# A change to a kernel

A Trainium2 kernel in raw Bass. Each change is traced through the code before it is run; then its result is given, and at the end why.

## The inputs

The reference program's inputs, by name, type and shape:

~~~text
r_ds_input: float32 [2048, 13]
r_sp_input: int32 [2048, 26]
L0_rec_emb_tables: float32 [26, 12500, 32]
L0_rec_lin_tables: float32 [26, 12500, 1]
L0_rec_lin_w: float32 [1, 13]
L0_rec_lin_b: float32 [1]
L0_rec_w1: float32 [256, 45]
L0_rec_b1: float32 [256]
L0_rec_w2: float32 [128, 256]
L0_rec_b2: float32 [128]
L0_rec_fw: float32 [1, 128]
L0_rec_fb: float32 [1]
~~~

## The kernel

This version passes the check below. Lines that stand in the diff are not repeated here, as marked.

~~~python
import concourse.bass as bass
from concourse import mybir
from contextlib import ExitStack
def build_deep_fm(nc, dense_rows, sparse, cols, table, tabs, w1x, w2t, b2c, fwc, wlx, out):
    fp32 = mybir.dt.float32
    bf16 = mybir.dt.bfloat16
    fp16 = mybir.dt.float16
    f32r = mybir.dt.float32r
    i32 = mybir.dt.int32
    ALU = mybir.AluOpType
    ACT = mybir.ActivationFunctionType
    AX = mybir.AxisListType
    P = 128
    X, B = w1x.shape[0], dense_rows.shape[1]
    TILES = B // P
    F = sparse.shape[1] // TILES
    CATS = table.shape[0] // F
    W = table.shape[1]
    E = W - 1
    H1 = w1x.shape[1]
# ... lines 21 to 72 stand in the diff
            return ctx.enter_context(nc.sbuf_tensor(name, shape, dt))
        def pb(name, shape, dt=fp32):
            return ctx.enter_context(nc.psum_tensor(name, shape, dt))
        def sem(name):
            return ctx.enter_context(nc.semaphore(name))
        field_base = sb("field_base", [P, F], i32)
        idx_raw = sb("idx_raw", [P, TILES * F], i32)
        idx_wrap = sb("idx_wrap", [P, TILES * F], i32)
        row_idx = sb("row_idx", [P, TILES * F], i32)
        rows = [sb(f"rows{k}", [P, GMAX * W]) for k in range(RING)]
        squares = sb("squares", [P, GMAX * E])
        sums = sb("sums", [P, TILES + 1, V])
# ... lines 85 to 112 stand in the diff
        b2_sb = sb("b2_sb", [H2, 1])
        fw_sb = sb("fw_sb", [H2, 1])
        wl_sb = sb("wl_sb", [X, 1])
        h1 = sb("h1", [P, HC, N])
# ... lines 117 to 130 stand in the diff
        stage_in = sem("stage_in")
        first_in = [sem(f"first_in{c}") for c in range(CHUNKS)]
        codes_out = sem("codes_out")
        codes_in = [sem(f"codes_in{k}") for k in range(3)]
# ... lines 135 to 144 stand in the diff
        key_copied = sem("key_copied")
# ... lines 146 to 156 stand in the diff
        reduced = sem("reduced")
        folded = sem("folded")
        sums_squared = sem("sums_squared")
        lin_copied = sem("lin_copied")
        x_made = sem("x_made")
        h1_done = sem("h1_done")
        h1_made = sem("h1_made")
        h2_done = sem("h2_done")
        h2_made = sem("h2_made")
        y_done = sem("y_done")
        y_made = sem("y_made")
        stored = [sem(f"stored{k}") for k in range(2)]
        block = ctx.enter_context(nc.Block())
        @block.sync
        def _(sp):
            sp.dma_start(idx_raw[:, :], sparse).then_inc(idx_in, 16)
# ... lines 173 to 180 stand in the diff
            sp.dma_start(b2_sb[:, :], b2c).then_inc(weights_in, 16)
            sp.dma_start(fw_sb[:, :], fwc).then_inc(weights_in, 16)
            sp.dma_start(wl_sb[:, :], wlx).then_inc(weights_in, 16)
# ... lines 184 to 199 stand in the diff
                c = slice(BLOCK[m] * N + COLS[m].start, BLOCK[m] * N + COLS[m].stop)
                sp.dma_start(out[c, :].rearrange("n o -> o n"), y[:, m % 2, COLS[m]]).then_inc(stored[m % 2], 16)
            sp.wait_ge(stored[0], 16 * 3)
            sp.wait_ge(stored[1], 16 * 2)
# ... lines 204 to 212 stand in the diff
                               base=0, pattern=[[-1, P]], channel_multiplier=1).then_inc(made_ident, 1)
            for t in range(TILES):
                if t < 2:
                    pool.wait_ge(idx_set, t + 1)
                if t >= RING:
                    pool.wait_ge(reduced, 2 * (t - RING + 1))
                pool.nop(nofuse=True)
                for g in range(GF[t]):
                    at = t * F + F - GF[t] + g
                    pool.indirect_dma_start(
                        out=rows[t % RING][:, g * W:(g + 1) * W], out_offset=None, in_=table[:, :],
                        in_offset=bass.IndirectOffsetOnAxis(ap=row_idx[:, at:at + 1], axis=0),
                    ).then_inc(gathered_end if t == LAST and g >= SPLIT else gathered[t % RING], 16)
        @block.vector
        def _(dve):
            def table_rows(step, t0, t1):
                c = slice(t0 * F, t1 * F)
                nc.vector.tensor_scalar(idx_wrap[:, c], idx_raw[:, c], 0, CATS, ALU.is_lt,
                                        ALU.mult).then_inc(idx_step, 1)
                dve.wait_ge(idx_step, step + 1)
                nc.vector.scalar_tensor_tensor(idx_wrap[:, c], idx_raw[:, c], CATS - 1, idx_wrap[:, c], ALU.min,
                                               ALU.add).then_inc(idx_step, 1)
                dve.wait_ge(idx_step, step + 2)
# ... lines 236 to 241 stand in the diff
                else:
                    dve.wait_ge(key_copied, j)
                for k in range(k0, k1):
                    g = j * CHUNKS + k
                    if g >= SLOTS:
                        dve.wait_ge(gates_used, g - SLOTS + 1)
                    nc.vector.tensor_scalar(gates[:, g % SLOTS, :], bank_a[:, :], key_of[:, k:k + 1], None,
# ... lines 249 to 275 stand in the diff
                dve.wait_ge(squared, at + 1)
                nc.vector.tensor_reduce(sums[:, at, SQ], squares[:, f0 * E:f1 * E]
                                        .rearrange("p (f e) -> p e f", e=E), AX.X, ALU.add).then_inc(reduced, 1)
            def make_x(m):
                w = COLS[m]
                c = slice(BLOCK[m] * N + w.start, BLOCK[m] * N + w.stop)
                dve.wait_ge(sums_squared, m + 1)
                nc.vector.tensor_tensor(xT[SUM, c], sum_sq[SUM, w], TOTAL[m][SQ, w], ALU.subtract).then_inc(x_made, 1)
            dve.wait_ge(idx_in, 16)
            dve.wait_ge(made_ids, 1)
            table_rows(0, 0, 1)
            dve.wait_ge(made_ident, 2)
            nc.vector.tensor_copy(ident16[:, :], ident[:, :]).then_inc(consts_made, 1)
            dve.wait_ge(cols_in, 16)
            nc.vector.tensor_scalar(col_wrap[:, :], col_raw[:, :], 0, CATS, ALU.is_lt, ALU.mult).then_inc(col_step, 1)
            dve.wait_ge(col_step, 1)
            nc.vector.scalar_tensor_tensor(col_wrap[:, :], col_raw[:, :], CATS - 1, col_wrap[:, :], ALU.min,
                                           ALU.add).then_inc(col_step, 1)
            dve.wait_ge(col_step, 2)
            nc.vector.tensor_scalar(col_raw[:, :], col_wrap[:, :], 0, None, ALU.max).then_inc(col_step, 1)
            dve.wait_ge(col_step, 3)
# ... lines 297 to 309 stand in the diff
            nc.vector.tensor_copy(minus_key[:, :], key_i[:, 1, :]).then_inc(consts_made, 1)
            nc.vector.memset(one[:, :], 1.0).then_inc(consts_made, 1)
            dve.wait_ge(consts_made, 4)
            for k in range(CHUNKS):
                low_piece(0, k, k + 1)
# ... lines 315 to 361 stand in the diff
            sum_rows(LAST, LAST + 1, SPLIT, GF[LAST])
            make_x(BLOCKS)
# ... lines 364 to 378 stand in the diff
                g = j * CHUNKS + DVE_GATES + k
                act.wait_ge(distance_made, j * ACT_GATES + k + 1)
                if g >= SLOTS:
                    act.wait_ge(gates_used, g - SLOTS + 1)
                nc.scalar.activation(gates[:, g % SLOTS, :], distance[:, k, :], ACT.Relu, bias=one[:, 0:1],
                                     scale=-1.0).then_inc(act_gates, 1)
            def make_gates(j, k0, k1):
                act.wait_ge(act_gates, (j - 1) * ACT_GATES + k1)
                for k in range(k0, k1):
# ... lines 388 to 401 stand in the diff
                nc.scalar.activation(
# ... lines 403 to 408 stand in the diff
                act.wait_ge(folded, m + 1)
                nc.scalar.activation(sum_sq[SUM, w], TOTAL[m][SUM, w], ACT.Square).then_inc(sums_squared, 1)
                nc.scalar.copy(xT[LIN, c], TOTAL[m][LIN, w]).then_inc(lin_copied, 1)
            def relu1(m, c):
                w = COLS[m]
                act.wait_ge(h1_done, m * HC + c + 1)
                nc.scalar.activation(h1[:, c, w], (H1A, H1B)[c][m][:, w], ACT.Relu).then_inc(h1_made, 1)
            def relu2(m):
                w = COLS[m]
                act.wait_ge(h2_done, m + 1)
                nc.scalar.activation(h2[:, w], H2P[m][:, w], ACT.Relu, bias=b2_sb[:, 0:1]).then_inc(h2_made, 1)
            def sigmoid(m):
                w = COLS[m]
                act.wait_ge(y_done, m + 1)
                if m >= 2:
                    act.wait_ge(stored[m % 2], 16 * (m // 2))
                nc.scalar.activation(y[:, m % 2, w], YP[m][0:1, w], ACT.Sigmoid).then_inc(y_made, 1)
            for c in range(CHUNKS):
                act.wait_ge(first_in[c], 16)
                if c == DVE_GATES:
                    act.wait_ge(consts_made, 4)
                    act.wait_ge(key_spread, 2)
                if c >= DVE_GATES:
                    measure(0, c - DVE_GATES)
                high_piece(0, c, c + 1)
                if c >= DVE_GATES:
                    clip(0, c - DVE_GATES)
# ... lines 436 to 539 stand in the diff
            def layer2(m):
                w = COLS[m]
                pe.wait_ge(h1_made, m * HC + HC)
                for k in range(HC):
                    last = nc.tensor.matmul(H2P[m][:, w], w2_sb[:, k, :], h1[:, k, w], start=(k == 0), stop=(k == HC - 1))
                last.then_inc(h2_done, 1)
            def layer3(m):
                w = COLS[m]
                c = slice(BLOCK[m] * N + w.start, BLOCK[m] * N + w.stop)
# ... lines 549 to 599 stand in the diff
            layer3(4)
def kernel(r_ds_input, r_sp_input, L0_rec_emb_tables, L0_rec_lin_tables, L0_rec_lin_w, L0_rec_lin_b,
           L0_rec_w1, L0_rec_b1, L0_rec_w2, L0_rec_b2, L0_rec_fw, L0_rec_fb):
    import numpy as np
    import concourse.bacc as bacc
    from concourse.bass_utils import run_bass_kernel_spmd
    ds, sp, emb, lin, lin_w, lin_b, w1, b1, w2, b2, fw, fb = (np.asarray(a) for a in (
        r_ds_input, r_sp_input, L0_rec_emb_tables, L0_rec_lin_tables, L0_rec_lin_w, L0_rec_lin_b,
        L0_rec_w1, L0_rec_b1, L0_rec_w2, L0_rec_b2, L0_rec_fw, L0_rec_fb))
# ... lines 609 to 626 stand in the diff
        "cols": np.ascontiguousarray(sp[:, :M].T).reshape(M * (B // P), P),
        "table": both.reshape(F * C, E + 1),
        "tabs": by_lo(both[:M]),
        "w1x": np.concatenate([np.zeros((E, H1), w1.dtype), w1.T[:E], zero, w1.T[E:], b1.reshape(1, H1), zero], axis=0),
        "w2t": np.ascontiguousarray(w2.T),
        "b2c": b2.reshape(H2, 1),
        "fwc": fw.reshape(H2, 1),
        "wlx": np.concatenate([np.zeros((2 * E, 1), w1.dtype), one, lin_w.T, lin_b.reshape(1, 1), fb.reshape(1, 1)], axis=0),
    }
    nc = bacc.Bacc("TRN2", target_bir_lowering=False, num_devices=1)
    aps = [nc.dram_tensor(n, a.shape, mybir.dt.from_np(a.dtype), kind="ExternalInput").ap()
           for n, a in arrays.items()]
    out = nc.dram_tensor("out", (ds.shape[0], 1), mybir.dt.float32, kind="ExternalOutput").ap()
    build_deep_fm(nc, *aps, out)
    return run_bass_kernel_spmd(nc, [arrays], core_ids=[0]).results[0]["out"]
~~~

## The check

Each version is built for the chip and then run in the instruction-level simulator with its race detector on. The run must end, and the outputs must be finite and agree with the reference within bounds. A version can fail by a data race, a semaphore race, a deadlock, NaN or inf, wrong values, a read of memory that it has not written, or a refusal by the build. The simulator fills memory that was never written with NaN and refuses most reads of bytes that still belong to an earlier tile. The race detector takes semaphore waits and drains, with what follows from them, as order. Queue order serves between TensorE's matmuls and transposes, except in the row-tile case below; on another engine it does not order a compute instruction's write after an earlier compute instruction's read, whatever the distance. It also counts as data races, when nothing orders them, two engines on one PSUM bank and 32-partition quadrant, reads included; two matmuls from different row tiles of one tiling mode into one bank and quadrant; and two Pool instructions in which different Q7 cores both read or both write the same 16 partitions, the cores being counted from each operand's start partition. A wait on an engine's compute instruction covers its earlier compute instructions. Most reads of SBUF or PSUM bytes last written under another tensor's name are refused, padding included.

## Change 1, to the kernel above

~~~diff
--- before.py
+++ after.py
@@ -21,52 +21,54 @@
     H2 = w2t.shape[1]
     HC = H1 // P
     MMF = tabs.shape[0]
-    J, PARTS, CW, CHUNKS = 11, 3, 11, 9
-    M = J * CW + 1
-    TW = CHUNKS * PARTS * M
+    J, CHUNKS = 14, 7
+    CS = J * W
+    TW = CHUNKS * CS
     assert tabs.shape[2] == TW
     TB = 4
     N = TB * P
     BLOCKS = TILES // TB
-    PEF = [MMF - 1, MMF - 1, MMF, MMF]
+    PEF = [MMF - 1, MMF - 1, MMF - 1, MMF]
     GF = [F - PEF[t // TB] for t in range(TILES)]
     GMAX = max(GF)
     SQ, SUM, BOTH = slice(0, E), slice(E, 2 * E), slice(E, E + W)
     LIN = slice(2 * E, 2 * E + 1)
     V = E + W
-    RING = 3
-    SLOTS = 18
+    RING = 4
+    SLOTS = 3 * CHUNKS
     R = MMF * TILES
-    DVE_GATES = 4
+    DVE_GATES = 3
     ACT_GATES = CHUNKS - DVE_GATES
+    FIRST_DVE = 2
     FIRST_ACT = 2
-    PIECES = 3
-    PC = CHUNKS // PIECES
-    CS = PARTS * M
+    PIECE = [0, 3, 5, CHUNKS]
+    PIECES = len(PIECE) - 1
     def casts_until(f, k):
-        return k + 1 if f == 0 else CHUNKS + (f - 1) * PIECES + k // PC + 1
-    KEY, SUB = range(2)
+        return k + 1 if f == 0 else CHUNKS + (f - 1) * PIECES + sum(k >= c for c in PIECE)
+    MUL, SHIFT = 293, 12
+    assert all(h * MUL >> SHIFT == h // J for h in range(J * CHUNKS))
     JOBS = [(f, b) for f in range(MMF) for b in range(BLOCKS) if f < PEF[b]]
     NJ = len(JOBS)
+    PAIRS = 2 * NJ
+    CANDS = 3
     FIRST_OF = [min(j for j, (g, b) in enumerate(JOBS) if g == f) for f in range(MMF)]
     LAST_OF = [JOBS.index((PEF[b] - 1, b)) for b in range(BLOCKS)]
     CASTS = {FIRST_OF[f - 1] + g: (f, g) for f in range(1, MMF) for g in range(PIECES)}
-    TILE_AT = {2 * t + 2: t for t in range(11)}
-    TILE_AT[23], TILE_AT[24], TILE_AT[25] = 11, 12, 13
+    TILE_AT = {2 * t + 2: t for t in range(12)}
+    TILE_AT[26], TILE_AT[27], TILE_AT[28] = 12, 13, 14
     LAST = TILES - 1
     SPLIT = GF[LAST] - 3
     def gathered_until(t):
         return 16 * sum(GF[u] for u in range(t % RING, t + 1, RING))
-    F1, F2, L1A, L1B, L2, L3 = range(6)
-    A0, A1 = LAST_OF[0] + 2, LAST_OF[0] + 3
-    STEPS = {(A0, 0): (0, F1), (A0, 2): (0, F2), (A0, 5): (0, L1A), (A0, 7): (0, L1B),
-             (A1, 0): (0, L2), (A1, 2): (0, L3), (A1, 4): (1, F1), (A1, 6): (1, F2),
-             (A1 + 1, 0): (1, L1A), (A1 + 1, 2): (1, L1B), (A1 + 1, 4): (1, L2), (A1 + 1, 6): (1, L3),
-             (NJ - 1, 6): (2, F1), (NJ - 1, 8): (2, F2)}
-    assert A1 + 1 == NJ - 2
+    def codes_until(j):
+        return 16 * (j // 3 + (j % 3 > 0))
+    TURN, L1A, L1B, L2, L3 = range(5)
+    AT = {(0, 3): TURN, (1, 5): L1A, (2, 1): L1B, (2, 6): L2, (3, 4): L3}
+    HIDDEN = {LAST_OF[m] + 2: m for m in range(BLOCKS - 1)}
+    assert len(HIDDEN) == BLOCKS - 1 and max(HIDDEN) == NJ - 1
     COLS = [slice(0, N)] * 3 + [slice(0, N - P), slice(N - P, N)]
     BLOCK = [0, 1, 2, 3, 3]
-    codes_dram = nc.dram_tensor("codes_dram", (2, R, P), fp16).ap()
+    codes_dram = nc.dram_tensor("codes_dram", (R, P), fp16).ap()
     ctx = ExitStack()
     with ctx:
         def sb(name, shape, dt=fp32):
@@ -85,28 +87,29 @@
         col_raw = sb("col_raw", [R, P], i32)
         col_wrap = sb("col_wrap", [R, P], i32)
         col_hi = sb("col_hi", [R, P], i32)
-        col_chunk = sb("col_chunk", [R, P], i32)
-        col_code = sb("col_code", [R, 2, P], fp16)
-        codes = [sb(f"codes{k}", [P, 2, N], fp16) for k in range(3)]
+        col_code = sb("col_code", [R, P], fp16)
+        codes = [sb(f"codes{k}", [P, N], fp16) for k in range(3)]
         distance = sb("distance", [P, ACT_GATES, N], bf16)
         gates = sb("gates", [P, SLOTS, N], f32r)
         key_i = sb("key_i", [P, 2, CHUNKS], i32)
         key_of = sb("key_of", [P, CHUNKS])
         minus_key = sb("minus_key", [P, CHUNKS])
         one = sb("one", [P, 1])
-        part_i = sb("part_i", [P, 1], i32)
-        sub_i = sb("sub_i", [P, 1], i32)
-        sub_id = sb("sub_id", [P, 1])
         stage = sb("stage", [P, TW])
-        high = [sb(f"high{k}", [P, CHUNKS, PARTS, M], f32r) for k in range(2)]
-        low = [sb(f"low{k}", [P, CHUNKS, PARTS, M], f32r) for k in range(2)]
-        acc = sb("acc", [M, BLOCKS, PARTS, N])
-        sq_acc = sb("sq_acc", [M, BLOCKS, PARTS, N])
+        high = [sb(f"high{k}", [P, CHUNKS, CS], f32r) for k in range(2)]
+        low = [sb(f"low{k}", [P, CHUNKS, CS], f32r) for k in range(2)]
+        sub_hi = sb("sub_hi", [P, TILES * MMF], i32)
+        sub_work = sb("sub_work", [P, TILES * MMF], i32)
+        sub_of = sb("sub_of", [P, TILES * MMF])
+        sub_i = sb("sub_i", [P, J], i32)
+        sub_id = sb("sub_id", [P, J])
+        mask = sb("mask", [P, TILES, MMF, J], fp16)
+        masked = [sb(f"masked{k}", [P, 2, CS]) for k in range(2)]
+        picks = sb("picks", [P, TILES, MMF, W])
+        pick_sq = sb("pick_sq", [P, TB, MMF, E])
+        pick_sums = sb("pick_sums", [P, TILES, V])
         ident = sb("ident", [P, P])
         ident16 = sb("ident16", [P, P], fp16)
-        fold = sb("fold", [P, PARTS, V])
-        fold_sq = sb("fold_sq", [P, PARTS, E + 1])
-        fold_part = sb("fold_part", [P, CW])
         xT = sb("xT", [X, B])
         w1_sb = sb("w1_sb", [X, H1])
         w2_sb = sb("w2_sb", [P, HC, H2])
@@ -117,14 +120,15 @@
         h2 = sb("h2", [P, N])
         sum_sq = sb("sum_sq", [2 * E, N])
         y = sb("y", [1, 2, N])
-        cand = [pb(f"cand{k}", [P, PARTS, N]) for k in range(2)]
+        cand = [pb(f"cand{k}", [P, 2, N]) for k in range(CANDS)]
         bank_a = pb("bank_a", [P, N])
         bank_b = pb("bank_b", [P, N])
-        TOTAL = [bank_b, bank_b, bank_b, bank_a, cand[0][:, 1, :]]
-        H1A = [bank_b, bank_b, cand[0][:, 0, :], cand[1][:, 0, :], cand[1][:, 0, :]]
-        H1B = [bank_b, bank_b, cand[0][:, 1, :], cand[1][:, 1, :], cand[1][:, 1, :]]
-        H2P = [bank_b, bank_b, cand[0][:, 2, :], cand[1][:, 2, :], cand[1][:, 2, :]]
-        YP = [bank_b, bank_b, bank_b, cand[0][:, 0, :], cand[0][:, 2, :]]
+        end = [cand[(PAIRS + k) % CANDS] for k in range(CANDS)]
+        TOTAL = [bank_b, bank_b, bank_b, bank_a, bank_b]
+        H1A = [bank_b, bank_b, bank_b, end[0][:, 0, :], end[2][:, 0, :]]
+        H1B = [bank_b, bank_b, bank_b, end[0][:, 1, :], end[2][:, 1, :]]
+        H2P = [bank_b, bank_b, bank_b, end[1][:, 0, :], end[0][:, 0, :]]
+        YP = [bank_b, bank_b, bank_b, end[1][:, 1, :], bank_a]
         idx_in = sem("idx_in")
         cols_in = sem("cols_in")
         weights_in = sem("weights_in")
@@ -135,10 +139,11 @@
         made_ids = sem("made_ids")
         made_ident = sem("made_ident")
         consts_made = sem("consts_made")
-        fold_step = sem("fold_step")
         idx_step = sem("idx_step")
         idx_set = sem("idx_set")
         col_step = sem("col_step")
+        sub_step = sem("sub_step")
+        x_rest_made = sem("x_rest_made")
         high_made = sem("high_made")
         low_made = sem("low_made")
         key_spread = sem("key_spread")
@@ -146,11 +151,12 @@
         distance_made = sem("distance_made")
         dve_gates = sem("dve_gates")
         act_gates = sem("act_gates")
+        half_matched = sem("half_matched")
         gates_used = sem("gates_used")
         picked = sem("picked")
-        summed = sem("summed")
-        picked_squared = sem("picked_squared")
-        sq_summed = sem("sq_summed")
+        pick_summed = sem("pick_summed")
+        picks_squared = sem("picks_squared")
+        picks_reduced = sem("picks_reduced")
         gathered = [sem(f"gathered{k}") for k in range(RING)]
         gathered_end = sem("gathered_end")
         squared = sem("squared")
@@ -173,8 +179,8 @@
             sp.dma_start(col_raw[:, :], cols).then_inc(cols_in, 16)
             for c in range(CHUNKS):
                 sp.dma_start(stage[:, c * CS:(c + 1) * CS], tabs[0, :, c * CS:(c + 1) * CS]).then_inc(first_in[c], 16)
-            sp.wait_ge(col_step, 9)
-            sp.dma_start(codes_dram.rearrange("q r p -> r q p"), col_code[:, :, :]).then_inc(codes_out, 16)
+            sp.wait_ge(col_step, 7)
+            sp.dma_start(codes_dram, col_code[:, :]).then_inc(codes_out, 16)
             sp.dma_start(xT[V:X, :], dense_rows).then_inc(weights_in, 16)
             sp.dma_start(w1_sb[:, :], w1x).then_inc(weights_in, 16)
             sp.dma_start(w2_sb[:, :, :], w2t.rearrange("(c p) n -> p c n", p=P)).then_inc(weights_in, 16)
@@ -184,16 +190,16 @@
             sp.wait_ge(codes_out, 16)
             def load_codes(j):
                 f, b = JOBS[j]
-                src = codes_dram[:, f * TILES + b * TB:f * TILES + (b + 1) * TB, :].rearrange("q t p -> q (t p)")
-                sp.dma_start(codes[j % 3][:, :, :], src.unsqueeze(0).broadcast_to([P, 2, N])
-                             ).then_inc(codes_in[j % 3], 16)
-            for j in range(3):
+                src = codes_dram[f * TILES + b * TB:f * TILES + (b + 1) * TB, :].rearrange("t p -> (t p)")
+                sp.dma_start(codes[j % 3][:, :], src.unsqueeze(0).broadcast_to([P, N])).then_inc(codes_in[j % 3], 16)
+            for j in range(1, 4):
                 load_codes(j)
             for f in range(1, MMF):
                 sp.wait_ge(low_made, casts_until(f - 1, CHUNKS - 1))
                 sp.dma_start(stage[:, :], tabs[f, :, :]).then_inc(stage_in, 16)
-                for j in range(FIRST_OF[f - 1] + 3, min(FIRST_OF[f] + 3, NJ)):
-                    sp.wait_ge(picked, j - 2)
+                for j in range(FIRST_OF[f - 1] + 4, min(FIRST_OF[f] + 4, NJ)):
+                    sp.wait_ge(distance_made, (j - 2) * ACT_GATES)
+                    sp.wait_ge(key_copied, j - 3)
                     load_codes(j)
             for m in range(BLOCKS + 1):
                 sp.wait_ge(y_made, m + 1)
@@ -204,9 +210,9 @@
         @block.gpsimd
         def _(pool):
             pool.iota(field_base[:, :], pattern=[[CATS, F]], base=0, channel_multiplier=0).then_inc(made_ids, 1)
-            pool.iota(part_i[:, :], pattern=[[0, 1]], base=0, channel_multiplier=1).then_inc(made_ids, 1)
             pool.iota(key_i[:, 0, :], pattern=[[P, CHUNKS]], base=0, channel_multiplier=1).then_inc(made_ids, 1)
             pool.iota(key_i[:, 1, :], pattern=[[-P, CHUNKS]], base=0, channel_multiplier=-1).then_inc(made_ids, 1)
+            pool.iota(sub_i[:, :], pattern=[[1, J]], base=0, channel_multiplier=0).then_inc(made_ids, 1)
             pool.memset(ident[:, :], 0.0).then_inc(made_ident, 1)
             pool.wait_ge(made_ident, 1)
             pool.affine_select(out=ident[:, :], in_=ident[:, :], compare_op=ALU.not_equal, fill=1.0,
@@ -236,6 +242,25 @@
                 nc.vector.scalar_tensor_tensor(
                     row_idx[:, c].rearrange("p (t f) -> p t f", f=F), idx_wrap[:, c].rearrange("p (t f) -> p t f", f=F),
                     0, field_base[:, :].unsqueeze(1).broadcast_to([P, t1 - t0, F]), ALU.max, ALU.add).then_inc(idx_set, 1)
+            def make_masks():
+                nc.vector.tensor_scalar(sub_hi[:, :].rearrange("p (t f) -> p t f", f=MMF),
+                                        idx_wrap[:, :].rearrange("p (t f) -> p t f", f=F)[:, :, 0:MMF], 0, None,
+                                        ALU.max).then_inc(sub_step, 1)
+                dve.wait_ge(sub_step, 1)
+                nc.vector.tensor_scalar(sub_hi[:, :], sub_hi[:, :], 7, None, ALU.arith_shift_right).then_inc(sub_step, 1)
+                dve.wait_ge(sub_step, 2)
+                nc.vector.tensor_scalar(sub_work[:, :], sub_hi[:, :], MUL, None, ALU.mult).then_inc(sub_step, 1)
+                dve.wait_ge(sub_step, 3)
+                nc.vector.tensor_scalar(sub_work[:, :], sub_work[:, :], SHIFT, None,
+                                        ALU.arith_shift_right).then_inc(sub_step, 1)
+                dve.wait_ge(sub_step, 4)
+                nc.vector.scalar_tensor_tensor(sub_of[:, :], sub_work[:, :], -J, sub_hi[:, :], ALU.mult,
+                                               ALU.add).then_inc(sub_step, 1)
+                dve.wait_ge(sub_step, 5)
+                nc.vector.tensor_tensor(mask[:, :, :, :].rearrange("p t f s -> p (t f) s"),
+                                        sub_of[:, :].unsqueeze(2).broadcast_to([P, TILES * MMF, J]),
+                                        sub_id[:, :].unsqueeze(1).broadcast_to([P, TILES * MMF, J]),
+                                        ALU.is_equal).then_inc(sub_step, 1)
             def make_gates(j, k0, k1):
                 if j == 0:
                     dve.wait_ge(key_spread, 1)
@@ -249,27 +274,38 @@
                                             ALU.is_equal).then_inc(dve_gates, 1)
             def low_piece(f, c0, c1):
                 dve.wait_ge(high_made, casts_until(f, c1 - 1))
-                nc.vector.tensor_tensor(low[f % 2][:, c0:c1, :, :].rearrange("p c q m -> p (c q m)"),
+                nc.vector.tensor_tensor(low[f % 2][:, c0:c1, :].rearrange("p c m -> p (c m)"),
                                         stage[:, c0 * CS:c1 * CS],
-                                        high[f % 2][:, c0:c1, :, :].rearrange("p c q m -> p (c q m)"),
+                                        high[f % 2][:, c0:c1, :].rearrange("p c m -> p (c m)"),
                                         ALU.subtract).then_inc(low_made, 1)
-            def pick(j):
+            def pick(j, h):
                 f, b = JOBS[j]
-                into = acc[:, b, :, :] if f == 0 else cand[j % 2][0:M, :, :]
-                dve.wait_ge(gates_used, (j + 1) * CHUNKS)
-                nc.vector.scalar_tensor_tensor(
-                    into, codes[j % 3][0:M, SUB, :].unsqueeze(1).broadcast_to([M, PARTS, N]), sub_id[0:M, 0:1],
-                    cand[j % 2][0:M, :, :], ALU.is_equal, ALU.mult).then_inc(picked, 1)
-                if f > 0:
-                    dve.wait_ge(picked, j + 1)
-                    nc.vector.tensor_tensor(acc[:, b, :, :], acc[:, b, :, :], cand[j % 2][0:M, :, :],
-                                            ALU.add).then_inc(summed, 1)
-            def add_squares(j):
-                f, b = JOBS[j]
-                dve.wait_ge(picked_squared, j + 1)
-                if f > 0:
-                    nc.vector.tensor_tensor(sq_acc[:, b, :, :], sq_acc[:, b, :, :], cand[j % 2][0:M, :, :],
-                                            ALU.add).then_inc(sq_summed, 1)
+                p = 2 * j + h
+                t = b * TB + 2 * h
+                if h == 0:
+                    dve.wait_ge(half_matched, j + 1)
+                else:
+                    dve.wait_ge(gates_used, (j + 1) * CHUNKS)
+                if p >= 2:
+                    dve.wait_ge(pick_summed, p - 1)
+                nc.vector.tensor_tensor(masked[p % 2][:, :, :].rearrange("p t (s w) -> p t s w", w=W),
+                                        cand[p % CANDS][:, :, 0:CS].rearrange("p t (s w) -> p t s w", w=W),
+                                        mask[:, t:t + 2, f, :].unsqueeze(3).broadcast_to([P, 2, J, W]),
+                                        ALU.mult).then_inc(picked, 1)
+                dve.wait_ge(picked, p + 1)
+                nc.vector.tensor_reduce(picks[:, t:t + 2, f, :],
+                                        masked[p % 2][:, :, :].rearrange("p t (s w) -> p t w s", w=W),
+                                        AX.X, ALU.add).then_inc(pick_summed, 1)
+            def sum_picks(b):
+                c = slice(b * TB, (b + 1) * TB)
+                dve.wait_ge(pick_summed, 2 * (LAST_OF[b] + 1))
+                nc.vector.tensor_reduce(pick_sums[:, c, BOTH], picks[:, c, 0:PEF[b], :].rearrange("p t f w -> p t w f"),
+                                        AX.X, ALU.add).then_inc(picks_reduced, 1)
+            def sum_pick_squares(b):
+                dve.wait_ge(picks_squared, b + 1)
+                nc.vector.tensor_reduce(pick_sums[:, b * TB:(b + 1) * TB, SQ],
+                                        pick_sq[:, :, 0:PEF[b], :].rearrange("p t f e -> p t e f"),
+                                        AX.X, ALU.add).then_inc(picks_reduced, 1)
             def sum_rows(t, at, f0, f1):
                 nc.vector.tensor_reduce(sums[:, at, BOTH], rows[t % RING][:, f0 * W:f1 * W]
                                         .rearrange("p (f w) -> p w f", w=W), AX.X, ALU.add).then_inc(reduced, 1)
@@ -297,13 +333,11 @@
             nc.vector.tensor_scalar(col_hi[:, :], col_raw[:, :], 7, None, ALU.arith_shift_right).then_inc(col_step, 1)
             nc.vector.tensor_scalar(col_wrap[:, :], col_raw[:, :], P - 1, None, ALU.bitwise_and).then_inc(col_step, 1)
             dve.wait_ge(col_step, 5)
-            nc.vector.tensor_scalar(col_raw[:, :], col_hi[:, :], 373, None, ALU.mult).then_inc(col_step, 1)
+            nc.vector.tensor_scalar(col_hi[:, :], col_hi[:, :], MUL, None, ALU.mult).then_inc(col_step, 1)
             dve.wait_ge(col_step, 6)
-            nc.vector.tensor_scalar(col_chunk[:, :], col_raw[:, :], 12, None, ALU.arith_shift_right).then_inc(col_step, 1)
+            nc.vector.tensor_scalar(col_raw[:, :], col_hi[:, :], SHIFT, None, ALU.arith_shift_right).then_inc(col_step, 1)
             dve.wait_ge(col_step, 7)
-            nc.vector.scalar_tensor_tensor(col_code[:, KEY, :], col_chunk[:, :], P, col_wrap[:, :], ALU.mult,
-                                           ALU.add).then_inc(col_step, 1)
-            nc.vector.scalar_tensor_tensor(col_code[:, SUB, :], col_chunk[:, :], -J, col_hi[:, :], ALU.mult,
+            nc.vector.scalar_tensor_tensor(col_code[:, :], col_raw[:, :], P, col_wrap[:, :], ALU.mult,
                                            ALU.add).then_inc(col_step, 1)
             dve.wait_ge(made_ids, 4)
             nc.vector.tensor_copy(key_of[:, :], key_i[:, 0, :]).then_inc(consts_made, 1)
@@ -315,47 +349,36 @@
                 if k < DVE_GATES:
                     make_gates(0, k, k + 1)
             table_rows(2, 1, TILES)
-            nc.vector.tensor_scalar(sub_i[:, :], part_i[:, :], 373, None, ALU.mult).then_inc(consts_made, 1)
+            nc.vector.tensor_copy(sub_id[:, :], sub_i[:, :]).then_inc(consts_made, 1)
             dve.wait_ge(consts_made, 5)
-            nc.vector.tensor_scalar(sub_i[:, :], sub_i[:, :], 12, None, ALU.arith_shift_right).then_inc(consts_made, 1)
-            dve.wait_ge(consts_made, 6)
-            nc.vector.tensor_copy(sub_id[:, :], sub_i[:, :]).then_inc(consts_made, 1)
+            make_masks()
             make_gates(1, 0, DVE_GATES)
-            nc.vector.memset(fold[:, :, :], 0.0).then_inc(fold_step, 1)
-            nc.vector.memset(fold_sq[:, :, :], 0.0).then_inc(fold_step, 1)
-            nc.vector.tensor_reduce(fold_part[:, :], ident[:, 0:J * CW].rearrange("p (s j) -> p j s", j=CW), AX.X,
-                                    ALU.add).then_inc(fold_step, 1)
-            dve.wait_ge(fold_step, 3)
-            for q in range(PARTS):
-                nc.vector.tensor_copy(fold[:, q, E + q * CW:E + (q + 1) * CW], fold_part[:, :]).then_inc(fold_step, 1)
-                nc.vector.tensor_copy(fold_sq[:, q, q * CW:(q + 1) * CW], fold_part[:, :]).then_inc(fold_step, 1)
-            nc.vector.memset(xT[SQ, :], 0.0).then_inc(fold_step, 1)
+            nc.vector.memset(xT[SQ, :], 0.0).then_inc(x_rest_made, 1)
             dve.wait_ge(weights_in, 16 * 6)
-            nc.vector.tensor_scalar(w1_sb[SUM, :], w1_sb[SUM, :], 0.5, None, ALU.mult).then_inc(fold_step, 1)
-            dve.wait_ge(consts_made, 7)
+            nc.vector.tensor_scalar(w1_sb[SUM, :], w1_sb[SUM, :], 0.5, None, ALU.mult).then_inc(x_rest_made, 1)
+            dve.wait_ge(sub_step, 6)
             for j in range(NJ):
-                pick(j)
+                pick(j, 0)
+                if j - 1 in LAST_OF:
+                    sum_pick_squares(LAST_OF.index(j - 1))
                 if j + 2 < NJ:
-                    make_gates(j + 2, 0, 2)
-                add_squares(j)
+                    make_gates(j + 2, 0, FIRST_DVE)
+                pick(j, 1)
+                if j + 1 in HIDDEN:
+                    make_x(HIDDEN[j + 1])
+                if j in LAST_OF:
+                    sum_picks(LAST_OF.index(j))
                 if j + 2 < NJ:
-                    make_gates(j + 2, 2, DVE_GATES)
+                    make_gates(j + 2, FIRST_DVE, DVE_GATES)
                 if j in CASTS:
                     f, g = CASTS[j]
-                    low_piece(f, g * PC, (g + 1) * PC)
-                if j == NJ - 1:
-                    make_x(2)
+                    low_piece(f, PIECE[g], PIECE[g + 1])
                 if j in TILE_AT:
                     t = TILE_AT[j]
                     dve.wait_ge(gathered[t % RING], gathered_until(t))
                     sum_rows(t, t, 0, GF[t])
-                if j == A0 - 1:
-                    make_x(0)
-                if j == A1 - 1:
-                    make_x(1)
-            dve.wait_ge(gathered[(LAST - 1) % RING], gathered_until(LAST - 1))
-            sum_rows(LAST - 1, LAST - 1, 0, GF[LAST - 1])
-            make_x(3)
+            sum_pick_squares(BLOCKS - 1)
+            make_x(BLOCKS - 1)
             dve.wait_ge(gathered[LAST % RING], gathered_until(LAST) - 16 * (GF[LAST] - SPLIT))
             sum_rows(LAST, LAST, 0, SPLIT)
             dve.wait_ge(gathered_end, 16 * (GF[LAST] - SPLIT))
@@ -364,15 +387,15 @@
         @block.scalar
         def _(act):
             def high_piece(f, c0, c1):
-                nc.scalar.copy(high[f % 2][:, c0:c1, :, :].rearrange("p c q m -> p (c q m)"),
+                nc.scalar.copy(high[f % 2][:, c0:c1, :].rearrange("p c m -> p (c m)"),
                                stage[:, c0 * CS:c1 * CS]).then_inc(high_made, 1)
             def copy_keys(j):
-                act.wait_ge(codes_in[j % 3], 16 * (j // 3 + 1))
+                act.wait_ge(codes_in[j % 3], codes_until(j))
                 act.wait_ge(dve_gates, j * DVE_GATES)
-                nc.scalar.copy(bank_a[:, :], codes[j % 3][:, KEY, :]).then_inc(key_copied, 1)
+                nc.scalar.copy(bank_a[:, :], codes[j % 3][:, :]).then_inc(key_copied, 1)
             def measure(j, k):
                 c = DVE_GATES + k
-                keys = bank_b[:, :] if j == 0 else codes[j % 3][:, KEY, :]
+                keys = bank_b[:, :] if j == 0 else codes[j % 3][:, :]
                 nc.scalar.activation(distance[:, k, :], keys, ACT.Square,
                                      bias=minus_key[:, c:c + 1]).then_inc(distance_made, 1)
             def clip(j, k):
@@ -388,14 +411,12 @@
                     measure(j, k)
                 for k in range(k0, k1):
                     clip(j, k)
-            def square_picked(j):
-                f, b = JOBS[j]
-                if f == 0:
-                    act.wait_ge(picked, j + 1)
-                    nc.scalar.activation(sq_acc[:, b, :, :], acc[:, b, :, :], ACT.Square).then_inc(picked_squared, 1)
-                else:
-                    act.wait_ge(summed, j + 1 - BLOCKS)
-                    nc.scalar.activation(cand[j % 2][0:M, :, :], cand[j % 2][0:M, :, :], ACT.Square).then_inc(picked_squared, 1)
+            def square_picks(b):
+                act.wait_ge(pick_summed, 2 * (LAST_OF[b] + 1))
+                if b >= 1:
+                    act.wait_ge(picks_reduced, 2 * b)
+                nc.scalar.activation(pick_sq[:, :, 0:PEF[b], :], picks[:, b * TB:(b + 1) * TB, 0:PEF[b], 0:E],
+                                     ACT.Square).then_inc(picks_squared, 1)
             def square_rows(t, at, f0, f1):
                 if at >= 1:
                     act.wait_ge(reduced, 2 * at)
@@ -403,6 +424,9 @@
                     squares[:, f0 * E:f1 * E].rearrange("p (f e) -> p f e", e=E),
                     rows[t % RING][:, f0 * W:f1 * W].rearrange("p (f w) -> p f w", w=W)[:, :, 0:E],
                     ACT.Square).then_inc(squared, 1)
+            def square_tile(t):
+                act.wait_ge(gathered[t % RING], gathered_until(t))
+                square_rows(t, t, 0, GF[t])
             def square_sums(m):
                 w = COLS[m]
                 c = slice(BLOCK[m] * N + w.start, BLOCK[m] * N + w.stop)
@@ -436,104 +460,77 @@
             copy_keys(1)
             make_gates(1, 0, ACT_GATES)
             act.wait_ge(weights_in, 16 * 6)
-            def square_tile(t):
-                act.wait_ge(gathered[t % RING], gathered_until(t))
-                square_rows(t, t, 0, GF[t])
             for j in range(NJ):
-                if j == A0:
-                    relu1(0, 1)
                 if j + 2 < NJ:
                     copy_keys(j + 2)
                     make_gates(j + 2, 0, FIRST_ACT)
-                if j == A1:
-                    relu1(1, 0)
-                square_picked(j)
-                if j == A0:
-                    relu2(0)
-                if j == A1:
-                    relu1(1, 1)
+                if j in HIDDEN:
+                    square_sums(HIDDEN[j])
+                if j - 1 in LAST_OF:
+                    square_picks(LAST_OF.index(j - 1))
                 if j + 2 < NJ:
                     make_gates(j + 2, FIRST_ACT, ACT_GATES)
+                if j in HIDDEN:
+                    relu1(HIDDEN[j], 0)
                 if j in CASTS:
                     f, g = CASTS[j]
                     if g == 0:
                         act.wait_ge(stage_in, 16 * f)
                         if f >= 2:
                             act.wait_ge(gates_used, FIRST_OF[f - 1] * CHUNKS)
-                    high_piece(f, g * PC, (g + 1) * PC)
-                if j == A0 - 1:
-                    square_sums(0)
-                if j == A0:
-                    sigmoid(0)
-                if j == A1:
-                    relu2(1)
+                    high_piece(f, PIECE[g], PIECE[g + 1])
+                if j in HIDDEN:
+                    relu1(HIDDEN[j], 1)
+                    relu2(HIDDEN[j])
+                    sigmoid(HIDDEN[j])
                 if j in TILE_AT:
                     square_tile(TILE_AT[j])
-                if j == A0 - 1:
-                    relu1(0, 0)
-                if j == A0:
-                    square_sums(1)
-                if j == A1:
-                    sigmoid(1)
-            square_sums(2)
-            relu1(2, 0)
-            relu1(2, 1)
-            relu2(2)
-            sigmoid(2)
-            square_tile(LAST - 1)
-            square_sums(3)
-            relu1(3, 0)
-            relu1(3, 1)
-            relu2(3)
-            sigmoid(3)
-            act.wait_ge(gathered[LAST % RING], gathered_until(LAST) - 16 * (GF[LAST] - SPLIT))
-            square_rows(LAST, LAST, 0, SPLIT)
-            act.wait_ge(gathered_end, 16 * (GF[LAST] - SPLIT))
-            square_rows(LAST, LAST + 1, SPLIT, GF[LAST])
-            square_sums(4)
-            relu1(4, 0)
-            relu1(4, 1)
-            relu2(4)
-            sigmoid(4)
+            square_picks(BLOCKS - 1)
+            for m in (BLOCKS - 1, BLOCKS):
+                if m == BLOCKS:
+                    act.wait_ge(gathered[LAST % RING], gathered_until(LAST) - 16 * (GF[LAST] - SPLIT))
+                    square_rows(LAST, LAST, 0, SPLIT)
+                    act.wait_ge(gathered_end, 16 * (GF[LAST] - SPLIT))
+                    square_rows(LAST, LAST + 1, SPLIT, GF[LAST])
+                square_sums(m)
+                relu1(m, 0)
+                relu1(m, 1)
+                relu2(m)
+                sigmoid(m)
         @block.tensor
         def _(pe):
-            def chunk(j, k):
+            def chunk(j, i, k):
                 f, b = JOBS[j]
                 g = j * CHUNKS + k
-                if k < DVE_GATES:
-                    pe.wait_ge(dve_gates, j * DVE_GATES + k + 1)
-                else:
-                    pe.wait_ge(act_gates, j * ACT_GATES + (k - DVE_GATES) + 1)
-                if j == FIRST_OF[f] and (f == 0 or k % PC == 0):
-                    pe.wait_ge(low_made, casts_until(f, k))
-                for q in range(PARTS):
-                    for s, part in enumerate((high, low)):
-                        last = nc.tensor.matmul(cand[j % 2][0:M, q, :], part[f % 2][:, k, q, :], gates[:, g % SLOTS, :],
-                                                start=(k == 0 and s == 0), stop=(k == CHUNKS - 1 and s == 1))
-                last.then_inc(gates_used, 1)
-            def fold_sums(m):
-                b, w = BLOCK[m], COLS[m]
-                pe.wait_ge(summed, LAST_OF[b] + 1 - BLOCKS)
-                for q in range(PARTS):
-                    nc.tensor.matmul(TOTAL[m][0:V, w], fold[0:M, q, :], acc[:, b, q, w], start=(q == 0), stop=False)
-            def fold_squares(m):
-                b, w = BLOCK[m], COLS[m]
-                pe.wait_ge(sq_summed, LAST_OF[b] + 1 - BLOCKS)
-                for q in range(PARTS):
-                    nc.tensor.matmul(TOTAL[m][SQ, w], fold_sq[0:M, q, 0:E], sq_acc[:, b, q, w], start=False, stop=False)
-            def turn_sums(m, tiles):
-                for at in tiles:
-                    t = min(at, LAST) % TB
+                if i == 0:
+                    if k < DVE_GATES:
+                        pe.wait_ge(dve_gates, j * DVE_GATES + k + 1)
+                    else:
+                        pe.wait_ge(act_gates, j * ACT_GATES + (k - DVE_GATES) + 1)
+                    if j == FIRST_OF[f] and (f == 0 or k in PIECE):
+                        pe.wait_ge(low_made, casts_until(f, k))
+                to = cand[(2 * j + i // 2) % CANDS][:, i % 2, 0:CS]
+                gate = gates[:, g % SLOTS, i * P:(i + 1) * P]
+                nc.tensor.matmul(to, gate, high[f % 2][:, k, :], start=(k == 0), stop=False)
+                last = nc.tensor.matmul(to, gate, low[f % 2][:, k, :], start=False, stop=(k == CHUNKS - 1))
+                if i == TB - 1:
+                    last.then_inc(gates_used, 1)
+                elif i == 1 and k == CHUNKS - 1:
+                    last.then_inc(half_matched, 1)
+            def turn(m, t, parts):
+                c = slice(t % TB * P, (t % TB + 1) * P)
+                nc.tensor.matmul(TOTAL[m][0:V, c], pick_sums[:, t, :], ident[:, :], start=True, stop=False)
+                for at in parts:
                     pe.wait_ge(reduced, 2 * at + 2)
-                    last = nc.tensor.matmul(TOTAL[m][0:V, t * P:(t + 1) * P], sums[:, at, :], ident[:, :],
-                                            start=False, stop=(at == tiles[-1]))
-                last.then_inc(folded, 1)
+                    last = nc.tensor.matmul(TOTAL[m][0:V, c], sums[:, at, :], ident[:, :], start=False,
+                                            stop=(at == parts[-1]))
+                return last
             def layer1(m, k):
                 w = COLS[m]
                 c = slice(BLOCK[m] * N + w.start, BLOCK[m] * N + w.stop)
                 pe.wait_ge(lin_copied, m + 1)
                 pe.wait_ge(x_made, m + 1)
-                if k == 1 and m < 2:
+                if k == 1 and m < BLOCKS - 1:
                     pe.wait_ge(h1_made, m * HC + 1)
                 nc.tensor.matmul((H1A, H1B)[k][m][:, w], w1_sb[:, k * P:(k + 1) * P], xT[:, c], start=True,
                                  stop=True).then_inc(h1_done, 1)
@@ -549,51 +546,52 @@
                 pe.wait_ge(h2_made, m + 1)
                 nc.tensor.matmul(YP[m][0:1, w], wl_sb[:, :], xT[:, c], start=True, stop=False)
                 nc.tensor.matmul(YP[m][0:1, w], fw_sb[:, :], h2[:, w], start=False, stop=True).then_inc(y_done, 1)
+            def turn_block(m):
+                pe.wait_ge(y_made, m)
+                pe.wait_ge(picks_reduced, 2 * m + 2)
+                for t in range(m * TB, (m + 1) * TB):
+                    last = turn(m, t, [t])
+                last.then_inc(folded, 1)
             pe.wait_ge(consts_made, 1)
-            pe.wait_ge(col_step, 9)
+            pe.wait_ge(col_step, 8)
             for bank in (bank_a, bank_b):
                 for t in range(TB):
                     last = nc.tensor.matmul(bank[:, t * P:(t + 1) * P], ident16[0:TB, t:t + 1].broadcast_to([TB, P]),
-                                            col_code[0:TB, KEY, :], start=True, stop=True)
+                                            col_code[0:TB, :], start=True, stop=True)
                 last.then_inc(key_spread, 1)
-            for j in range(NJ):
-                if 2 <= j < BLOCKS + 2:
-                    pe.wait_ge(picked, j - 1)
-                elif j >= BLOCKS + 2:
-                    pe.wait_ge(sq_summed, j - 1 - BLOCKS)
-                for k in range(CHUNKS):
-                    chunk(j, k)
-                    if (j, k) in STEPS:
-                        m, step = STEPS[j, k]
-                        if step == F1:
-                            pe.wait_ge(y_made, m)
-                            fold_sums(m)
-                        elif step == F2:
-                            fold_squares(m)
-                            turn_sums(m, range(m * TB, (m + 1) * TB))
-                        elif step == L2:
-                            layer2(m)
-                        elif step == L3:
-                            layer3(m)
-                        else:
-                            layer1(m, step - L1A)
-                if j == 0:
-                    pe.wait_ge(weights_in, 16 * 6)
-                    pe.wait_ge(fold_step, 11)
-            layer1(2, 0)
-            layer1(2, 1)
-            fold_sums(3)
-            layer2(2)
-            fold_squares(3)
-            layer3(2)
-            turn_sums(3, range(LAST - 3, LAST))
-            fold_sums(4)
-            fold_squares(4)
+            for k in range(CHUNKS):
+                for i in range(TB):
+                    chunk(0, i, k)
+            pe.wait_ge(weights_in, 16 * 6)
+            pe.wait_ge(x_rest_made, 2)
+            for j in range(1, NJ):
+                for i in range(TB):
+                    p = 2 * j + i // 2
+                    if i % 2 == 0 and p >= CANDS:
+                        pe.wait_ge(picked, p - CANDS + 1)
+                    for k in range(CHUNKS):
+                        chunk(j, i, k)
+                        if j in HIDDEN and (i, k) in AT:
+                            m, step = HIDDEN[j], AT[i, k]
+                            if step == TURN:
+                                turn_block(m)
+                            elif step == L2:
+                                layer2(m)
+                            elif step == L3:
+                                layer3(m)
+                            else:
+                                layer1(m, step - L1A)
+            pe.wait_ge(picked, PAIRS)
+            pe.wait_ge(picks_reduced, 2 * BLOCKS)
+            for t in range(LAST - 3, LAST):
+                last = turn(BLOCKS - 1, t, [t])
+            last.then_inc(folded, 1)
             layer1(3, 0)
             layer1(3, 1)
             layer2(3)
             layer3(3)
-            turn_sums(4, [LAST, LAST + 1])
+            pe.wait_ge(y_made, BLOCKS - 1)
+            turn(4, LAST, [LAST, LAST + 1]).then_inc(folded, 1)
             layer1(4, 0)
             layer1(4, 1)
             layer2(4)
@@ -609,18 +607,15 @@
     B = sp.shape[0]
     F, C, E = emb.shape
     H1, H2 = w1.shape[0], w2.shape[0]
-    P, M = 128, 7
-    J, PARTS, CHUNKS = 11, 3, 9
+    P, M = 128, 8
+    J, CHUNKS = 14, 7
     zero = np.zeros((1, H1), w1.dtype)
     one = np.ones((1, 1), w1.dtype)
     both = np.concatenate([emb, lin], axis=2)
     def by_lo(a):
         m, c, w = a.shape
         a = np.concatenate([a, np.zeros((m, CHUNKS * J * P - c, w), a.dtype)], axis=1)
-        a = a.reshape(m, CHUNKS, J, P, PARTS, w // PARTS).transpose(0, 3, 1, 4, 2, 5)
-        a = a.reshape(m, P, CHUNKS, PARTS, J * (w // PARTS))
-        a = np.concatenate([a, np.zeros((m, P, CHUNKS, PARTS, 1), a.dtype)], axis=4)
-        return np.ascontiguousarray(a).reshape(m, P, CHUNKS * PARTS * (J * (w // PARTS) + 1))
+        return np.ascontiguousarray(a.reshape(m, CHUNKS, J, P, w).transpose(0, 3, 1, 2, 4)).reshape(m, P, CHUNKS * J * w)
     arrays = {
         "dense_rows": np.concatenate([np.ascontiguousarray(ds.T), np.ones((2, B), ds.dtype)], axis=0),
         "sparse": np.ascontiguousarray(sp.reshape(B // P, P, F).transpose(1, 0, 2)).reshape(P, (B // P) * F),
~~~

### Trace

1. The hunks, in order.
   - Constants: J 14, CHUNKS 7, CS = J*W, RING 4, SLOTS 21, DVE_GATES 3, ACT_GATES 4, PIECE [0,3,5,7], PEF [7,7,7,8], new TILE_AT and HIDDEN; `codes_dram` becomes (R, P).
   - Buffers: `acc`, `sq_acc`, `fold*`, `part_i` and `col_chunk` go. `sub_*`, `mask`, `masked`, `picks`, `pick_sq` and `pick_sums` come. `col_code` and `codes` lose a dimension.
   - PSUM: three `cand` pairs, `bank_a`, `bank_b`, new end aliases.
   - Semaphores: `half_matched`, `pick_summed`, `picks_squared`, `picks_reduced`, `sub_step` and `x_rest_made` replace the older ones.
   - SP: the wait before the code store becomes `col_step` 7; code loads run from j = 1 and wait on `distance_made` and `key_copied`.
   - Pool: `part_i` iota out, `sub_i` iota in.
   - DVE: `make_masks`, two-part `pick`, pick sums, shorter code computation, new main loop.
   - ACT: `square_picks`, new loop. PE: gates become stationary, `turn` replaces the folds.
   - Host: table layout by chunk, sub, row.

2. Sizes. E + 1 = PARTS*CW = 33 in the old fold, so W = 33 and CS = 462, below the 512 fp32 of a bank. Three pairs of two banks plus `bank_a` and `bank_b` make exactly eight. SBUF loses `acc` and `sq_acc`, 2 * 24576 bytes per partition. It gains about 46 KiB in picks, masks, gates and one row slot, while codes, distance and fold shrink too, so the total does not grow.

3. Index arithmetic. `h * 293 >> 12`: h = 13 gives 3809, so 0; h = 14 gives 4102, so 1; h = 83 gives 24319, so 5; h = 84 gives 24612, so 6; h = 97 gives 28421, so 6. All equal h // 14. The largest code is 6*128 + 127 = 895, exact in fp16. The host's (m, P, chunk, J, w) layout agrees with `high[:, k, s*W + w]`.

4. Does the new count on `col_step` fit its waits? The DVE instructions with `.then_inc(col_step, 1)` are:
   - `col_wrap` is_lt (1), min/add (2), `col_raw` max (3);
   - `col_hi` shift (4), `col_wrap` bitwise_and (5);
   - `col_hi` times MUL (6);
   - `col_raw` shift (7);
   - after `dve.wait_ge(col_step, 7)`, `scalar_tensor_tensor(col_code[:, :], col_raw[:, :], P, col_wrap[:, :], ...)` (8).

   The old code had two final writers, 8 and 9, and both readers waited for 9. Now the tensor engine has `pe.wait_ge(col_step, 8)`, which covers the write.

5. The other reader is SP: `sp.wait_ge(col_step, 7)` then `sp.dma_start(codes_dram, col_code[:, :])`. Value 7 is reached when the shift into `col_raw` completes. The same value releases DVE to start writing `col_code`, so the DMA read and the DVE write are released together. Is there another order? Earlier SP instructions are loads of `idx_raw`, `col_raw` and the stage chunks, and none of them waits for increment 8. No printed SP wait stands between the two lines. The Trainium skill's overview says engines run in parallel and are ordered only by semaphores. The write of all R rows of `col_code` is therefore unordered with the DMA's read of them. This is a fault on every schedule in the sense of the race detector. The values may still come out right, since the DMA page gives about 0.6 µs to the first byte on SP's path.

6. Code loads. `codes_until(1)` = 16, (2) = 16, (3) = 16, (4) = 32, (6) = 32, which fits slot j % 3 with job 0 unloaded. Reloading for j = 4 waits for `distance_made` 8 and `key_copied` 1, thus the readers of job 1. The last load, j = 28, waits for 104 and 25, the readers of job 25. ACT reaches those in its iteration 23, before it needs codes 28 in iteration 26. This part closes.

7. Candidate rotation. Pair p uses `cand[p % 3]`. At j = 1, i = 2, p = 3 waits for `picked` 1, the read of pair 0. At j = 28, p = 56 waits for `picked` 54, covering pair 53. `half_matched` rises at i = 1, k = 6, after the first pair's last matmul, also in job 0 where k is the outer loop. Each accumulation group has its own bank, so `start=(k == 0)` clears no other group.

8. Gates and table pieces. A gate for job j + 2 needs the same slot of job j - 1, whose `gates_used` comes at i = 3. DVE asks for it after `pick(j, 0)`, when job j has passed its first half. No cycle appears. `casts_until` for f = 1 gives 8, 9, 10, matching three casts after seven; `k in PIECE` puts the matmul waits at 0, 3 and 5. `high[f % 2]` is refilled only after all earlier jobs of field f - 2.

9. Masks and sums. `sub_step` runs 1 to 6 and DVE waits 6 before picking. `consts_made` 5 covers `sub_id`, and `sub_i` is the fourth `made_ids`, awaited. `masked[p % 2]` is rewritten after `pick_summed` p - 1, its previous reduce. `picks_reduced` reaches 2*m + 2 after both reductions of block m, which `turn_block` awaits. The multiply has one PSUM input and one SBUF input, which the PSUM page allows on VectorE.

10. Weighing. The constants, rotation, code slots and masks close. The store of `col_code` to DRAM does not: its wait stops one increment short of the only write of that buffer. It occurs early, before any field after the first. An uninitialised read would need the DMA to sample before the write lands, which is less likely than the detector naming the unordered pair. The forecast is a data race on `col_code` between VectorE's write and SP's DMA.

Verdict before the run: it fails with a data race (chance of passing: 3 in 100).

### Result

The version failed with a data race.

~~~text
RaceCondition: Single-core race (core 0)
WRITE(col_code) without proper synchronization with prior op READ(col_code) that updates codes_out to 16, but this WRITE only waited on codes_out >= 0. The prior op is SDMA packets on HWDGE queue of SP (qSPDynamicHW) engines 0,1,2,3,4,5,6,7,8,9,10,11,12,13,14,15 (#9 on engine 0).
Prior Instruction I-62 :  SP DMACopy wait:S[col_step]>=7 out=[dt.float16@codes_dram_set:[[128, 128], [1, 128]]] in=[dt.float16@col_code_set:[[128, 128], [1, 128]]] queue=qSPDynamicHW mode=Copy oob_is_err=True cce_op=AluOpType.bypass single_packet=False ant_dge_precooked=True  update:S[codes_out]+=16
Current Instruction I-1140 : DVE TensorScalarPtr wait:S[col_step]>=7 out=[dt.float16@col_code_set:[[128, 128], [1, 128]]] in=[dt.int32@col_raw_set:[[128, 128], [1, 128]], 128, dt.int32@col_wrap_set:[[128, 128], [1, 128]]] op0=AluOpType.mult reverse0=False op1=AluOpType.add reverse1=False apply_transpose=False is_tensor_scalar_addr=False is_scalar_tensor_tensor=True is_tensor_tensor_scan=False negate_second_output=False  update:S[col_step]++1
~~~

## Trying a fix

Step 5 found this fault. I-62 is SP's store, released at `col_step` 7 and updating `codes_out`; I-1140 is the DVE write of `col_code`, released by the same 7. The store needs increment 8. The second edit cures a separate circular wait, explained in the forecast.

~~~diff
--- before.py
+++ after.py
@@ -180,5 +180,5 @@
             for c in range(CHUNKS):
                 sp.dma_start(stage[:, c * CS:(c + 1) * CS], tabs[0, :, c * CS:(c + 1) * CS]).then_inc(first_in[c], 16)
-            sp.wait_ge(col_step, 7)
+            sp.wait_ge(col_step, 8)
             sp.dma_start(codes_dram, col_code[:, :]).then_inc(codes_out, 16)
             sp.dma_start(xT[V:X, :], dense_rows).then_inc(weights_in, 16)
@@ -365,10 +365,10 @@
                     make_gates(j + 2, 0, FIRST_DVE)
                 pick(j, 1)
-                if j + 1 in HIDDEN:
-                    make_x(HIDDEN[j + 1])
                 if j in LAST_OF:
                     sum_picks(LAST_OF.index(j))
                 if j + 2 < NJ:
                     make_gates(j + 2, FIRST_DVE, DVE_GATES)
+                if j + 1 in HIDDEN:
+                    make_x(HIDDEN[j + 1])
                 if j in CASTS:
                     f, g = CASTS[j]
~~~

Count 8 orders the store after the write. Behind it, DVE at j = 25 waits in `make_x(0)` for ACT's `square_sums(0)` with `dve_gates` at 83, while ACT at j = 26 first waits for 84 in `copy_keys(28)`. Making job 27's last gate before `make_x` breaks that cycle; no count changes. The later blocks' waits close in the new order. A further fault in the rewritten tail remains the main risk. Chance of passing: 84 in 100.

The patched version passed the check.

The run confirms the two edits together; the patched version was not run on a chip. It cures the race. No run tested the reorder alone, so the circular wait rests on the printed lines, which bear it out: `make_x` stands before the third gate. The patch gives up that earlier place for `make_x`, now behind `sum_picks` and the last gate.

## Why change 1 failed

The deciding rule is the check's own, that semaphore waits count as order: a reader has to be ordered after the last write of its buffer, here by a wait for the count that this write raises. The Trainium skill's overview likewise orders engines through semaphores. Before the change, the store waited for 9, the count after both halves of `col_code`.

On a chip (not run) the hazard is real, since the store could send stale bytes to `codes_dram`. Whether it would is a matter of timing: the Trainium skill's DMA page gives about 0.6 µs to first byte, a latency and not a guarantee.

The trace in hindsight. The forecast before the failing run was right, and steps 4 and 5 decided it. The result settles step 10's doubt about which report comes first.

Step 8's "No cycle appears" is wrong by the printed lines. It follows the wait on `gates_used`, but not the one on `dve_gates` in `copy_keys`. That wait needs all three VectorE gates of the previous job, and at j = 25 `make_x(0)` stands before the third. The race ended the first run before it could show this.

The patched version's pass settles for the check that the rotation, masks and code slots hold.

To carry over. When a change shortens or lengthens a chain of instructions that count on one semaphore, renumber the chain and check every reader of its final buffer against the count its last writer raises, not the count that writer waits for. When it also reorders the engines' loops, follow each new wait to its producer and see what that producer waits for first.
